# A change to a kernel

A Trainium2 kernel in raw Bass. Each change is traced through the code before it is run; then its result is given, and at the end why.

## The inputs

From the reference program:

~~~python
kernel_name = 'mk_xattn_ffn_d1_seqx_r8_0d5e2b'
~~~

The reference program's inputs, by name, type and shape:

~~~text
x: float32 [4, 256, 256]
ctx_512: float32 [4, 256, 64]
L0_xattn_W_k: float32 [64, 64]
L0_xattn_b_k: float32 [64]
L0_xattn_ln_gamma: float32 [256]
L0_xattn_ln_beta: float32 [256]
L0_ffn_router_w: float32 [32, 256]
L0_ffn_router_b: float32 [32]
L0_ffn_gate_w: float32 [32, 192, 256]
L0_ffn_up_w: float32 [32, 192, 256]
L0_ffn_down_w: float32 [32, 256, 192]
L0_ffn_shared_gate_w: float32 [192, 256]
L0_ffn_shared_up_w: float32 [192, 256]
L0_ffn_shared_down_w: float32 [256, 192]
~~~

## The kernel

This version passes the check below. Parts that the changes do not touch are left out, as marked.

~~~python
from contextlib import ExitStack
import concourse.bass as bass
from concourse import mybir
F32 = mybir.dt.float32
BF16 = mybir.dt.bfloat16
I32 = mybir.dt.int32
U32 = mybir.dt.uint32
ALU = mybir.AluOpType
ACT = mybir.ActivationFunctionType
AX = mybir.AxisListType
P = 128
B, S, H = 4, 256, 256
D = 64
NE, TOPK, I = 32, 4, 192
ROUTED_SCALE = 1.8
T = B * S
NT = T // P
TB = S // P
HALF = NT // 2
RSQRT_BITS = 0x5F3759DF
HC = H // P
GU = 2 * I
ROUTES = T * TOPK
PAIRS = NE // 2
PARTS = 4
PART_ROWS = P // PARTS
SPILL_PAIRS = 15
OFTEN = 2
LISTS_AFTER = 6
SPILL_SLOTS = 2 * SPILL_PAIRS * PARTS
TILES = NE + 2 * SPILL_PAIRS
SLOTS = 4
RING = 8
LEAD = 4
GROUP = 4
SHARED = NE
LATE = 24
BEFORE_ROWS = 4
I0, I1 = 128, 64
LN_EPS, SIM_EPS = 1e-5, 1e-6
SIM_SCALE = float(H) ** -0.5
def build(nc, x, xT, ctxT, wkT, bk, gamma, beta, routerT, router_b, w_gu, w_da, w_db, out):
    es = ExitStack()
    with es:
        def sb(name, shape, dt=F32):
            return es.enter_context(nc.sbuf_tensor(name, shape, dt))
        def pb(name):
            return es.enter_context(nc.psum_tensor(name, [P, 512], F32))
        def sem(name):
            return es.enter_context(nc.semaphore(name))
        rows_d = nc.dram_tensor("rows_d", [T, H], F32, kind="Internal").ap()
        y_d = nc.dram_tensor("y_d", [ROUTES + TILES * P, H], F32, kind="Internal").ap()
        wgu = sb("wgu", [P, (NE + 1) * HC * GU])
        wda = sb("wda", [P, (NE + 1) * H])
        wdb = sb("wdb", [P, PAIRS + 1, H])
        LAST = NE - 1
        W = HC * GU
        def space(room, first, end):
            at = [first]
            def take(parts, words, dt=F32):
                a = room[0:parts, at[0]:at[0] + words]
                at[0] += words
                assert at[0] <= end
                return a if dt == F32 else a.bitcast(dt)
            return take
        NC = NT * TOPK
        scratch = space(wgu, LATE * W, LAST * W)
        ctxT_s = scratch(D + 1, T)
        wkT_s = scratch(D + 1, D)
# ... lines 70 to 88 left out
        rows_b = held(P, NE)
        spilled = space(wgu, 0, 4 * W)
        spill_prod = spilled(P, NC * NE)
        eqj = spilled(P, NC * NE // 2, BF16)
# ... lines 93 to 101 left out
        slot_e = spilled(P, 1)
        passed = spilled(P, NE)
        oh3 = oh.rearrange("p (n e) -> p n e", n=NC)
        oh4 = oh.rearrange("p (k c e) -> p k c e", k=NT, c=TOPK)
        prod4 = prod.rearrange("p (k c e) -> p k c e", k=NT, c=TOPK)
        prod3 = prod.rearrange("p (n e) -> p n e", n=NC)
        spill_prod3 = spill_prod.rearrange("p (n e) -> p n e", n=NC)
        eqj3 = eqj.rearrange("p (n j) -> p n j", n=NC)
        lists4 = lists.rearrange("p (n v j) -> p n v j", n=NC, v=3)
        spill_list4 = spill_list.rearrange("p (n v j) -> p n v j", n=NC, v=3)
        eqr3 = eqr.rearrange("p (n r) -> p n r", n=NC)
        xres = sb("xres", [P, NT, H])
        xn = sb("xn", [P, NT, H])
        xnT = sb("xnT", [P, HC, T])
        z2 = xn
        spill_eqr3 = xnT.rearrange("p c t -> p (c t)").bitcast(BF16).rearrange("p (n r) -> p n r", n=NC)
        rt_w = sb("rt_w", [P, HC, NE])
        rt_b = sb("rt_b", [1, NE])
        ones_row = sb("ones_row", [1, P])
        ident = sb("ident", [P, P])
        lower = sb("lower", [P, P], BF16)
        ones = sb("ones", [P, P], BF16)
        iota_f = sb("iota_f", [P, P])
        iota_b = sb("iota_b", [P, P], BF16)
        pcol = sb("pcol", [P, 1])
        dummy = sb("dummy_row", [P, TILES])
        tile_no = sb("tile_no", [P, NT, TOPK], BF16)
        choice_no = sb("choice_no", [P, NT, TOPK], BF16)
        mv = sb("mv", [P, NT, 2])
        rs = sb("rs", [P, NT])
        rs_s = sb("rs_s", [P, NT])
# ... lines 133 to 160 left out
        ps_g = [pb(f"ps_g{n}") for n in range(2)]
        ps_h = [pb(f"ps_h{n}") for n in range(2)]
        ps_y = [pb(f"ps_y{n}") for n in range(2)]
# ... lines 164 to 187 left out
        dve_step, pool_step = sem("dve_step"), sem("pool_step")
        s_gu, s_silu, s_mul, s_hT, s_hTc, s_dn, s_sum = (
            sem(n) for n in ("s_gu", "s_silu", "s_mul", "s_hT", "s_hTc", "s_dn", "s_sum"))
        r_xT, r_xTc, r_gu, r_silu, r_mul, r_hT, r_hTc, r_dn, r_y = (
            sem(n) for n in ("r_xT", "r_xTc", "r_gu", "r_silu", "r_mul", "r_hT", "r_hTc", "r_dn", "r_y"))
# ... lines 193 to 195 left out
        def w_up(e, c):
            return wgu[:, (e * HC + c) * GU:(e * HC + c + 1) * GU]
        def w_up_all(e):
            return wgu[:, e * HC * GU:(e + 1) * HC * GU]
        def w_down0(e):
            return wda[:, e * H:(e + 1) * H]
        def w_down1(e):
            at = e % 2 * I1
            return wdb[at:at + I1, e // 2, :]
        def spill_down1(s, n):
            at = s % 2 * I1
            return wdb[at:at + I1, s // 2 % 2 * PARTS + n, :]
        shared_h = [h[:, n * I:(n + 1) * I] for n in range(2)]
        shared_hT0 = [hT[:, 2 * n * P:(2 * n + 1) * P] for n in range(2)]
        shared_hT1 = [hT[0:I1, (2 * n + 1) * P:(2 * n + 2) * P] for n in range(2)]
        h_first = [h[:, 0:I0], h[:, I0:2 * I0]]
        h_rest = [h[:, 2 * I0:2 * I0 + I1], h[:, 2 * I0 + I1:2 * I]]
        hT_first = [hT[:, 0:P], hT[:, P:2 * P]]
        hT_rest = [hT[0:I1, 2 * P:3 * P], hT[I1:2 * I1, 2 * P:3 * P]]
        def sim_bank(k):
            return (ps_g, ps_y, ps_x, ps_h)[k // 2][k % 2]
        def kvT_bank(b):
            return sim_bank(HALF + b)[0:D, 0:S]
        def kv_bank(b):
            return sim_bank(HALF + b)[:, S:S + TB * D]
        def oT_bank(b):
            return sim_bank(HALF + b)[0:D, 0:S]
        block = es.enter_context(nc.Block())
        @block.sync
        def _(sp):
            xv = x.rearrange("(k p) h -> p k h", p=P)
            sp.dma_start(ctxT_s[0:D, :], ctxT).then_inc(ctx_in, 16)
            sp.dma_start(wkT_s[0:D, :], wkT).then_inc(ctx_in, 16)
            sp.dma_start(wkT_s[D:D + 1, :], bk).then_inc(ctx_in, 16)
            for n in range(2):
                sp.dma_start(xnT[:, :, n * 512:(n + 1) * 512], xT[:, :, n * 512:(n + 1) * 512]).then_inc(xT_in[n], 16)
                if n == 0:
                    sp.dma_start(gam, gamma.to_broadcast([D, S])).then_inc(affine_in, 16)
                    sp.dma_start(xres[:, 0:4, :], xv[:, 0:4, :]).then_inc(x_in[0], 16)
                    sp.dma_start(bet, beta.to_broadcast([P, S])).then_inc(affine_in, 16)
            sp.dma_start(xres[:, 4:8, :], xv[:, 4:8, :]).then_inc(x_in[1], 16)
            sp.dma_start(rt_w[:, :, :], routerT).then_inc(router_in, 16)
            sp.dma_start(rt_b[:, :], router_b).then_inc(router_in, 16)
            by_pair = w_db[:, 0:NE * H].rearrange("i (m t h) -> i m t h", t=2, h=H)
            def load_group(g):
                a, b, done = g * GROUP, (g + 1) * GROUP, w_group[g]
                sp.dma_start(wgu[:, a * HC * GU:b * HC * GU], w_gu[:, a * HC * GU:b * HC * GU]).then_inc(done, 16)
                sp.dma_start(wda[:, a * H:b * H], w_da[:, a * H:b * H]).then_inc(done, 16)
                for t in range(2):
                    sp.dma_start(wdb[t * I1:(t + 1) * I1, a // 2:b // 2, :], by_pair[:, a // 2:b // 2, t, :]).then_inc(done, 16)
            sp.dma_start(w_up_all(SHARED), w_gu[:, SHARED * HC * GU:(SHARED + 1) * HC * GU]).then_inc(w_shared, 16)
            sp.dma_start(w_down0(SHARED), w_da[:, SHARED * H:(SHARED + 1) * H]).then_inc(w_shared, 16)
            sp.dma_start(w_down1(SHARED), w_db[:, SHARED * H:(SHARED + 1) * H]).then_inc(w_shared, 16)
            for g in range(BEFORE_ROWS):
                load_group(g)
# ... lines 251 to 257 left out
            for e in range(LATE, NE):
# ... lines 259 to 265 left out
                sp.dma_start(w_up_all(e), w_gu[:, e * HC * GU:(e + 1) * HC * GU]).then_inc(done, 16)
                sp.dma_start(w_down0(e), w_da[:, e * H:(e + 1) * H]).then_inc(done, 16)
                sp.dma_start(w_down1(e), w_db[:, e * H:(e + 1) * H]).then_inc(done, 16)
            def load_spill(s):
                slot = s % SLOTS
                for n in range(PARTS):
                    sp.wait_ge(r_dn, 2 * LISTS_AFTER + 4 + 2 * s + n // 2 if s < SLOTS else NE + s - SLOTS + 1)
                    a = PARTS * s + n
                    e = nc.sync.value_load(slot_ei[a:a + 1, 0:1], min_val=0, max_val=NE - 1)
                    sp.dma_start(w_up_all(PARTS * slot + n), w_gu[:, bass.ds(e * (HC * GU), HC * GU)]).then_inc(w_slot[slot], 16)
                    sp.dma_start(w_down0(PARTS * slot + n), w_da[:, bass.ds(e * H, H)]).then_inc(w_slot[slot], 16)
                    sp.dma_start(spill_down1(s, n), w_db[:, bass.ds(e * H, H)]).then_inc(w_slot[slot], 16)
            n_pairs = nc.sync.value_load(spills[0:1, 0:1], min_val=0, max_val=SPILL_PAIRS)
            def spill_loads(first, end):
                for q in range(first, end):
                    with sp.If(n_pairs > q):
                        load_spill(2 * q)
                        load_spill(2 * q + 1)
# ... lines 284 to 294 left out
            for q in range(4):
                sp.wait_ge(final, 2 * q + 2)
                sp.dma_start(ov[:, 2 * q:2 * q + 2, :], xres[:, 2 * q:2 * q + 2, :]).then_inc(out_done, 16)
            sp.wait_ge(out_done, 64)
        @block.gpsimd
        def _(pool):
# ... lines 301 to 315 left out
            g.iota(choice_no[:, :, :], pattern=[[0, NT], [1, TOPK]], base=1, channel_multiplier=0,
                   allow_small_or_imprecise_dtypes=True).then_inc(pool_const, 1)
            for b in range(B):
                pool.wait_ge(kv_copied, 2 * b + 1)
# ... lines 320 to 322 left out
            def values(hot, into):
                for n, number in ((1, tile_no), (2, choice_no)):
                    last = g.tensor_tensor(into[:, :, n, :], hot, number[:, :, :].rearrange("p k c -> p (k c)").unsqueeze(2)
                                           .to_broadcast([P, NC, NE]), ALU.mult)
                return last
            pool.wait_ge(oh_ready, 2)
            values(oh3, lists4).then_inc(values_pool, 1)
            def gather(j):
                g.indirect_dma_start(xg[j % RING], None, rows_d, bass.IndirectOffsetOnAxis(ap=idx[:, j:j + 1], axis=0)).then_inc(
                    gathered[j % RING], 16)
            def scatter(j):
                pool.wait_ge(r_y, j + 1)
                g.indirect_dma_start(y_d, bass.IndirectOffsetOnAxis(ap=to[:, j:j + 1], axis=0), y[:, j % 4, :], None).then_inc(
                    scattered[j % 4], 16)
            def pair(m):
                scatter(2 * m)
                scatter(2 * m + 1)
                gather(2 * (m + LEAD))
                gather(2 * (m + LEAD) + 1)
# ... lines 342 to 355 left out
            def spill_pairs(first, end):
                for q in range(first, end):
                    with pool.If(n_pairs > q):
                        pair(PAIRS + q)
# ... lines 360 to 363 left out
        def _(act):
            a = nc.scalar
            a.preload_act_table_set("natural_log_exp_and_others")
            def copy_kv(b):
                act.wait_ge(kv_done, b + 1)
                a.activation(kvT[:, b, 0, :], kvT_bank(b), ACT.Copy, scale=1.0 / S).then_inc(kv_copied, 1)
                a.activation(kv[:, b * TB * D:(b + 1) * TB * D], kv_bank(b), ACT.Copy, scale=1.0 / S).then_inc(kv_copied, 1)
            def copy_outT(b):
                act.wait_ge(oT_done, b + 1)
                a.activation(outT[:, b * S:(b + 1) * S], oT_bank(b), ACT.Copy).then_inc(oT_copied, 1)
            def square(k):
                act.wait_ge(sim_done, k + 1)
                a.activation(z2[:, k, :], sim_bank(k)[:, 0:S], ACT.Square, accum_out=sq_sum[:, 0, k:k + 1]).then_inc(sq_done, 1)
            def guess_sim(n):
                cols = slice(n * HALF, (n + 1) * HALF)
                act.wait_ge(sim_arg, n + 1)
                a.activation(logs[:, 0, cols], arg[:, 0, cols], ACT.Ln).then_inc(sim_log, 1)
                act.wait_ge(sim_log, n + 1)
                a.activation(rs_s[:, cols], logs[:, 0, cols], ACT.Exp, scale=-0.5).then_inc(sim_guess, 1)
            def exponential(k):
                act.wait_ge(z_ready, k + 1)
                a.activation(z2[:, k, :], z2[:, k, :], ACT.Exp, bias=nmax[:, k:k + 1],
                             accum_out=esum[:, k:k + 1]).then_inc(exp_done, 1)
            def deviation(k):
                act.wait_ge(x2_added, k + 1)
                a.activation(xn[:, k, :], xres[:, k, :], ACT.Square, bias=less_mean[:, k:k + 1],
                             accum_out=sq_sum[:, 1, k:k + 1]).then_inc(dev_done, 1)
            def guess_row(n):
                cols = slice(n * HALF, (n + 1) * HALF)
                act.wait_ge(dev_done, (n + 1) * HALF)
                a.activation(logs[:, 1, cols], sq_sum[:, 1, cols], ACT.Ln, scale=1.0 / H, bias=eps_row[:, :]).then_inc(row_log, 1)
                act.wait_ge(row_log, n + 1)
                a.activation(rs[:, cols], logs[:, 1, cols], ACT.Exp, scale=-0.5).then_inc(row_guess, 1)
            def copy_xT(k):
                act.wait_ge(xT_done, k + 1)
                a.activation(xnT[:, :, k * P:(k + 1) * P], ps_x[k % 2][:, 0:HC * P].rearrange("p (c t) -> p c t", c=HC),
                             ACT.Copy).then_inc(xT_copied, 1)
            def copy_logits(k):
                act.wait_ge(logit_done, k + 1)
                a.activation(logits[:, k, :], ps_h[k % 2][:, 0:NE], ACT.Copy).then_inc(logit_copied, 1)
            def shared_silu(s):
                act.wait_ge(s_gu, s + 1)
                if s >= 2:
                    act.wait_ge(s_mul, s - 1)
                a.activation(sg[:, s % 2, :], ps_g[s % 2][:, 0:I], ACT.Silu).then_inc(s_silu, 1)
            def shared_copy(s):
                act.wait_ge(s_hT, s + 1)
                a.activation(shared_hT0[s % 2], ps_h[s % 2][:, 0:P], ACT.Copy)
                a.activation(shared_hT1[s % 2], ps_h[s % 2][0:I1, P:2 * P], ACT.Copy).then_inc(s_hTc, 1)
            copy_kv(0)
            copy_kv(1)
# ... lines 415 to 452 left out
            copy_xT(3)
            copy_logits(1)
            copy_logits(2)
            copy_logits(3)
            a.preload_act_table_set("silu_and_others")
            shared_silu(0)
            copy_xT(4)
            copy_xT(5)
            copy_logits(4)
            copy_xT(6)
            copy_logits(5)
            copy_xT(7)
            copy_logits(6)
            copy_logits(7)
            shared_silu(1)
            for s in range(NT):
                shared_copy(s)
                if s + 2 < NT:
                    shared_silu(s + 2)
            def copy_rows_T(j):
                act.wait_ge(r_xT, j + 1)
                a.activation(xgT[:, j % 2, :, :], ps_x[j % 2][:, 0:HC * P].rearrange("p (c t) -> p c t", c=HC), ACT.Copy).then_inc(r_xTc, 1)
            def silu(j):
                act.wait_ge(r_gu, j + 1)
                if j >= 2:
                    act.wait_ge(r_mul, j - 1)
                a.activation(sg[:, j % 2, :], ps_g[j % 2][:, 0:I], ACT.Silu).then_inc(r_silu, 1)
            def pair(m):
                silu(2 * m)
                silu(2 * m + 1)
                act.wait_ge(r_hT, 2 * m + 1)
                a.activation(hT_first[0], ps_h[0][:, 0:P], ACT.Copy).then_inc(r_hTc, 1)
                copy_rows_T(2 * m + 2)
                act.wait_ge(r_hT, 2 * m + 2)
                a.activation(hT[:, P:3 * P], ps_h[1][:, 0:2 * P], ACT.Copy).then_inc(r_hTc, 1)
                copy_rows_T(2 * m + 3)
            copy_rows_T(0)
            copy_rows_T(1)
            for m in range(PAIRS):
                pair(m)
            act.wait_ge(spill_ready, 1)
            n_pairs = a.value_load(spills[0:1, 0:1], min_val=0, max_val=SPILL_PAIRS)
            def spill_pairs(first, end):
                for q in range(first, end):
                    with act.If(n_pairs > q):
                        pair(PAIRS + q)
            spill_pairs(0, OFTEN)
            with act.If(n_pairs > OFTEN):
                spill_pairs(OFTEN, SPILL_PAIRS)
            act.wait_ge(top_ready, 1)
            a.activation(w4[:, :, :], w4[:, :, :], ACT.Exp).then_inc(wexp_done, 1)
        @block.tensor
        def _(pe):
            t = nc.tensor
            def project(b):
                pe.wait_ge(ctx_centred, b + 1)
                t.matmul(kvT_bank(b), wkT_s, ctxT_s[:, b * S:(b + 1) * S], start=True, stop=True)
                for c in range(TB):
                    k = b * TB + c
                    last = t.matmul(kv_bank(b)[:, c * D:(c + 1) * D], ctxT_s[:, k * P:(k + 1) * P], wkT_s, start=True, stop=True)
                last.then_inc(kv_done, 1)
            def attend(b):
                if b % 2 == 0:
                    pe.wait_ge(xT_in[b // 2], 16)
                pe.wait_ge(kv_copied, 2 * b + 2)
                for c in range(TB):
                    k = TB * b + c
                    last = t.matmul(oT_bank(b), kv[:, k * D:(k + 1) * D], xnT[:, c, b * S:(b + 1) * S],
                                    start=(c == 0), stop=(c == TB - 1))
                last.then_inc(oT_done, 1)
            def similarity(b):
                pe.wait_ge(oT_copied, b + 1)
                pe.wait_ge(kvT_scaled, b + 1)
                for k in range(TB * b, TB * b + TB):
                    t.matmul(sim_bank(k)[:, :], outT[:, k * P:(k + 1) * P], kvT[:, b, :, :].rearrange("p g s -> p (g s)"),
                             start=True, stop=True).then_inc(sim_done, 1)
            def transpose_x(k):
                pe.wait_ge(x2_ready, k + 1)
                if k >= 2:
                    pe.wait_ge(xT_copied, k - 1)
                for c in range(HC):
                    last = t.transpose(ps_x[k % 2][:, c * P:(c + 1) * P], xn[:, k, c * P:(c + 1) * P], ident[:, :])
                last.then_inc(xT_done, 1)
            def route(k):
                pe.wait_ge(xT_copied, k + 1)
                if k == 0:
                    pe.wait_ge(router_in, 32)
                if k >= 2:
                    pe.wait_ge(logit_copied, k - 1)
                for c in range(HC):
                    t.matmul(ps_h[k % 2][:, 0:NE], xnT[:, c, k * P:(k + 1) * P], rt_w[:, c, :], start=(c == 0), stop=False)
                t.matmul(ps_h[k % 2][:, 0:NE], ones_row[:, :], rt_b[:, :], start=False, stop=True).then_inc(logit_done, 1)
            def warm(count):
                for _ in range(count):
                    t.matmul(sim_bank(0)[:, 0:P], ones[:, :], ones[:, :], start=True, stop=True)
            pe.wait_ge(pool_const, 1)
            warm(40)
            pe.wait_ge(ctx_in, 48)
            project(0)
            project(1)
            attend(0)
            project(2)
            similarity(0)
            attend(1)
            project(3)
            similarity(1)
            attend(2)
            similarity(2)
            attend(3)
            similarity(3)
            def shared_up(s):
                if s >= 2:
                    pe.wait_ge(s_mul, s - 1)
                for c in range(HC):
                    last = t.matmul(ps_g[s % 2][:, 0:GU], xnT[:, c, s * P:(s + 1) * P], w_up(SHARED, c),
                                    start=(c == 0), stop=(c == HC - 1))
                last.then_inc(s_gu, 1)
            def shared_transpose(s):
                pe.wait_ge(s_mul, s + 1)
                pe.wait_ge(logit_copied, NT)
                t.transpose(ps_h[s % 2][:, 0:P], shared_h[s % 2][:, 0:I0], ident[:, :])
                t.transpose(ps_h[s % 2][0:I1, P:2 * P], shared_h[s % 2][:, I0:I], ident[:, :]).then_inc(s_hT, 1)
            def shared_down(s):
                pe.wait_ge(s_hTc, s + 1)
                if s >= 2:
                    pe.wait_ge(s_sum, s - 1)
                t.matmul(ps_y[s % 2][:, 0:H], shared_hT0[s % 2], w_down0(SHARED), start=True, stop=False)
                t.matmul(ps_y[s % 2][:, 0:H], shared_hT1[s % 2], w_down1(SHARED), start=False, stop=True).then_inc(s_dn, 1)
            def rank():
                pe.wait_ge(picked_ready, 1)
                pe.wait_ge(xT_copied, NT)
                ranks = ps_x[0][:, 0:NT * NE].rearrange("p (k e) -> p k e", k=NT)
                t.matmul(ranks, lower[:, :], picked, start=True, stop=False)
                for n in range(1, NT):
                    t.matmul(ranks[:, n:NT, :], ones[:, :], picked[:, 0:NT - n, :], start=False, stop=(n == NT - 1))
                for k in range(NT):
                    last = t.matmul(ps_x[0][:, NT * NE:(NT + 1) * NE], ones[:, :], picked[:, k, :], start=(k == 0), stop=(k == NT - 1))
                last.then_inc(rank_done, 1)
            def make_lists():
                pe.wait_ge(values_pool, 1)
                pe.wait_ge(values_dve, 1)
                for n in range(NC):
                    pe.wait_ge(eqr_ready, n + 1)
                    last = t.matmul(ps_x[1][:, 0:3 * NE], eqr3[:, n, :], lists4[:, n, :, :], start=(n == 0), stop=(n == NC - 1))
                last.then_inc(idx_done, 1)
            def make_spill_lists():
                pe.wait_ge(spill_values_pool, 1)
                pe.wait_ge(spill_values_dve, 1)
                pe.wait_ge(spill_eqr, 1)
                pe.wait_ge(r_xTc, 2 * LISTS_AFTER + 2)
                for n in range(NC):
                    last = t.matmul(ps_x[1][:, HC * P:HC * P + 3 * NE], spill_eqr3[:, n, :], spill_list4[:, n, :, :], start=(n == 0), stop=(n == NC - 1))
                last.then_inc(spill_idx_done, 1)
            for k in range(HALF + 1):
                if k < HALF:
                    if k == 0:
                        pe.wait_ge(sim_read, NT)
                    transpose_x(k)
                if k >= 1:
                    route(k - 1)
            pe.wait_ge(w_shared, 48)
            shared_up(0)
            shared_up(1)
            for k in range(HALF, NT + 1):
                if k < NT:
                    transpose_x(k)
                if k > HALF:
                    route(k - 1)
            for s in range(NT):
                shared_transpose(s)
                if s == 2:
                    rank()
                if s == 5:
                    make_lists()
                if s + 2 < NT:
                    shared_up(s + 2)
                shared_down(s)
            def rows_T(j):
                pe.wait_ge(gathered[j % RING], 16 * (j // RING + 1))
                if j >= 2:
                    pe.wait_ge(r_xTc, j - 1)
                if j == 2 * LISTS_AFTER + 3:
                    pe.wait_ge(spill_idx_read, 1)
                for c in range(HC):
                    last = t.transpose(ps_x[j % 2][:, c * P:(c + 1) * P], xg[j % RING][:, c * P:(c + 1) * P], ident[:, :])
                last.then_inc(r_xT, 1)
            def up(j):
                pe.wait_ge(r_xTc, j + 1)
                if j >= 2:
                    pe.wait_ge(r_mul, j - 1)
                for c in range(HC):
                    last = t.matmul(ps_g[j % 2][:, 0:GU], xgT[:, j % 2, c, :], w_up(j, c), start=(c == 0), stop=(c == HC - 1))
                last.then_inc(r_gu, 1)
            def spill_up(j):
                s = j - NE
                slot = s % SLOTS
                pe.wait_ge(w_slot[slot], 48 * PARTS * (s // SLOTS + 1))
                pe.wait_ge(r_xTc, j + 1)
                pe.wait_ge(r_mul, j - 1)
                for c in range(HC):
                    for n in range(PARTS):
                        rows = slice(n * PART_ROWS, (n + 1) * PART_ROWS)
                        last = t.matmul(ps_g[j % 2][rows, 0:GU], xgT[:, j % 2, c, rows], w_up(PARTS * slot + n, c),
                                        start=(c == 0), stop=(c == HC - 1), tile_position=(0, n * PART_ROWS))
                last.then_inc(r_gu, 1)
            def down(m):
                for n in range(2):
                    j = 2 * m + n
                    pe.wait_ge(r_hTc, j + 1)
                    if m >= 1:
                        pe.wait_ge(r_y, j - 1)
                    t.matmul(ps_y[n][:, 0:H], hT_first[n], w_down0(j), start=True, stop=False)
                for n in range(2):
                    t.matmul(ps_y[n][:, 0:H], hT_rest[n], w_down1(2 * m + n), start=False, stop=True).then_inc(r_dn, 1)
            def spill_down(m):
                for n in range(2):
# ... lines 669 to 672 left out
                    for part in range(PARTS):
                        rows = slice(part * PART_ROWS, (part + 1) * PART_ROWS)
                        t.matmul(ps_y[n][rows, 0:H], hT_first[n][:, rows], w_down0(PARTS * slot + part), start=True, stop=False, tile_position=(0, part * PART_ROWS))
                for n in range(2):
                    for part in range(PARTS):
                        rows = slice(part * PART_ROWS, (part + 1) * PART_ROWS)
                        last = t.matmul(ps_y[n][rows, 0:H], hT_rest[n][:, rows], spill_down1(2 * m + n - NE, part), start=False, stop=True, tile_position=(n * I1, part * PART_ROWS))
                    last.then_inc(r_dn, 1)
            def pair(m, spill):
                a, b = 2 * m, 2 * m + 1
                (spill_up if spill else up)(a)
                (spill_up if spill else up)(b)
                pe.wait_ge(r_mul, a + 1)
                t.transpose(ps_h[0][:, 0:P], h_first[0], ident[:, :]).then_inc(r_hT, 1)
                rows_T(a + 2)
                rows_T(b + 2)
                pe.wait_ge(r_mul, b + 1)
                t.transpose(ps_h[1][:, 0:P], h_first[1], ident[:, :])
                t.transpose(ps_h[1][:, P:2 * P], h[:, 2 * I0:2 * I], ident[:, :]).then_inc(r_hT, 1)
                (spill_down if spill else down)(m)
            pe.wait_ge(s_sum, NT)
            pe.wait_ge(rank_read, 1)
            pe.wait_ge(idx_read, 1)
            rows_T(0)
            rows_T(1)
            for m in range(PAIRS):
                if 2 * m >= LATE:
                    pe.wait_ge(w_pair[m - LATE // 2], 96)
                elif m % 2 == 0:
                    pe.wait_ge(w_group[m // 2], 64)
                pair(m, False)
                if m == LISTS_AFTER - 1:
                    make_spill_lists()
            pe.wait_ge(spill_ready, 1)
            n_pairs = t.value_load(spills[0:1, 0:1], min_val=0, max_val=SPILL_PAIRS)
            def spill_pairs(first, end):
                for q in range(first, end):
                    with pe.If(n_pairs > q):
                        pair(PAIRS + q, True)
            spill_pairs(0, OFTEN)
            with pe.If(n_pairs > OFTEN):
                spill_pairs(OFTEN, SPILL_PAIRS)
        @block.vector
        def _(dve):
            v = nc.vector
            steps = [0]
            def step_of(ins):
                steps[0] += 1
                ins.then_inc(dve_step, 1)
                return steps[0]
            def link(ins):
                dve.wait_ge(dve_step, step_of(ins))
            link(v.memset(ctxT_s[D:D + 1, :], 1.0))
            v.memset(ones_row[:, :], 1.0)
            v.memset(eps_row[:, :], LN_EPS)
            done = {}
            def keep(name, ins):
                done[name] = step_of(ins)
            def after(name):
                dve.wait_ge(dve_step, done[name])
            def sum_ctx(b):
                keep(("sum", b), v.tensor_reduce(ctx_sum[:, b:b + 1], ctxT_s[:, b * S:(b + 1) * S], AX.X, ALU.add, negate=True))
            def centre_ctx(b):
                after(("sum", b))
                v.tensor_scalar(ctxT_s[:, b * S:(b + 1) * S], ctxT_s[:, b * S:(b + 1) * S], float(S), ctx_sum[:, b:b + 1],
                                ALU.mult, ALU.add).then_inc(ctx_centred, 1)
            def columns(n):
                return slice(n * HALF, (n + 1) * HALF)
            def moments(n):
                dve.wait_ge(x_in[n], 16)
                for k in range(n * HALF, (n + 1) * HALF):
                    keep(("stats", k), v.bn_stats(stats[:, k, :], xres[:, k, :]))
                for k in range(n * HALF, (n + 1) * HALF):
                    after(("stats", k))
                    keep(("mv", k), v.bn_aggr(mv[:, k, :], stats[:, k, :]))
                after(("mv", n * HALF + HALF - 1))
                keep(("eps", n), v.tensor_scalar(eps_x[:, columns(n)], mv[:, columns(n), 1:2].rearrange("p k o -> p (k o)"),
                                                 SIM_EPS * H, SIM_EPS * H * LN_EPS, ALU.mult, ALU.add))
                keep(("less_mean", n), v.tensor_scalar(less_mean[:, columns(n)], mv[:, columns(n), 0:1].rearrange("p k o -> p (k o)"),
                                                       -1.0, -1.0 / S, ALU.mult, ALU.add))
            def sim_argument(n):
                dve.wait_ge(sq_done, (n + 1) * HALF)
                after(("eps", n))
                v.scalar_tensor_tensor(arg[:, 0, columns(n)], sq_sum[:, 0, columns(n)], 1.0 / S, eps_x[:, columns(n)],
                                       ALU.mult, ALU.add).then_inc(sim_arg, 1)
            def newton(stage, n, y0):
                a, b = arg[:, stage, columns(n)], part[:, stage, columns(n)]
                link(v.scalar_tensor_tensor(b, y0, -0.5, y0, ALU.mult, ALU.mult))
                link(v.tensor_tensor(b, b, a, ALU.mult))
                link(v.scalar_tensor_tensor(y0, b, 1.5, y0, ALU.add, ALU.mult))
            def sim_rsqrt(n):
                dve.wait_ge(sim_guess, n + 1)
                newton(0, n, rs_s[:, columns(n)])
            def scores(k):
                keep(("z", k), v.scalar_tensor_tensor(z2[:, k, :], sim_bank(k)[:, S:2 * S], rs_s[:, k:k + 1], bet, ALU.mult, ALU.add))
                dve.sem_inc(sim_read, 1)
            def highest(k):
                after(("z", k))
                v.tensor_reduce(nmax[:, k:k + 1], z2[:, k, :], AX.X, ALU.max, negate=True).then_inc(z_ready, 1)
            def inverse_sums(n):
                dve.wait_ge(exp_done, (n + 1) * HALF)
                link(v.reciprocal(rsum[:, columns(n)], esum[:, columns(n)]))
            def add_attention(k):
                v.scalar_tensor_tensor(xres[:, k, :], z2[:, k, :], rsum[:, k:k + 1], xres[:, k, :], ALU.mult, ALU.add).then_inc(x2_added, 1)
            def row_rsqrt(n):
                dve.wait_ge(dev_done, (n + 1) * HALF)
                link(v.tensor_scalar(arg[:, 1, columns(n)], sq_sum[:, 1, columns(n)], 1.0 / H, LN_EPS, ALU.mult, ALU.add))
                dve.wait_ge(row_guess, n + 1)
                newton(1, n, rs[:, columns(n)])
            def normalise(k):
                v.tensor_scalar(xn[:, k, :], xres[:, k, :], less_mean[:, k:k + 1], rs[:, k:k + 1], ALU.add, ALU.mult).then_inc(x2_ready, 1)
            def top_values(k):
                dve.wait_ge(logit_copied, k + 1)
                keep(("top", k), v.max(top[:, k, :], logits[:, k, :]))
            def top_experts(k):
                after(("top", k))
                keep(("topi", k), v.max_index(topi[:, k, :], top[:, k, :], logits[:, k, :]))
            def one_hot(n):
                after(("topi", (n + 1) * HALF - 1))
                link(v.tensor_copy(idxf[:, columns(n), :], topi[:, columns(n), 0:TOPK]))
                half = slice(n * NC // 2, (n + 1) * NC // 2)
                v.tensor_tensor(oh3[:, half, :], iota_f[:, 0:NE].unsqueeze(1).to_broadcast([P, NC // 2, NE]),
                                idxf[:, columns(n), :].rearrange("p k c -> p (k c)").unsqueeze(2).to_broadcast([P, NC // 2, NE]),
                                ALU.is_equal).then_inc(oh_ready, 1)
            def shared_product(s):
                dve.wait_ge(s_silu, s + 1)
                v.tensor_tensor(shared_h[s % 2], ps_g[s % 2][:, I:GU], sg[:, s % 2, :], ALU.mult).then_inc(s_mul, 1)
            def shared_sum(s):
                dve.wait_ge(s_dn, s + 1)
                v.tensor_tensor(xres[:, s, :], ps_y[s % 2][:, 0:H], xres[:, s, :], ALU.add).then_inc(s_sum, 1)
            dve.wait_ge(ctx_in, 48)
            sum_ctx(0)
            sum_ctx(1)
            centre_ctx(0)
            sum_ctx(2)
            centre_ctx(1)
            sum_ctx(3)
            centre_ctx(2)
            centre_ctx(3)
            moments(0)
            moments(1)
            dve.wait_ge(affine_in, 32)
            sim_argument(0)
            sim_rsqrt(0)
            scores(0)
# ... lines 818 to 872 left out
            dve.wait_ge(oh_ready, 2)
            link(v.tensor_tensor(twos, oh4[:, :, 0:2, :], oh4[:, :, 2:4, :], ALU.add))
            v.tensor_tensor(picked, twos[:, :, 0, :], twos[:, :, 1, :], ALU.add).then_inc(picked_ready, 1)
            shared_product(1)
            v.tensor_scalar(lists4[:, :, 0, :], oh3, pcol[:, :], None, ALU.mult).then_inc(values_dve, 1)
            shared_product(2)
            shared_sum(0)
            dve.wait_ge(rank_done, 1)
            ranks = ps_x[0][:, 0:NT * NE].rearrange("p (k e) -> p k e", k=NT)
            v.tensor_copy(total[:, :], ps_x[0][:, NT * NE:(NT + 1) * NE])
            link(v.tensor_tensor(prod4, oh4, ranks.unsqueeze(2).to_broadcast([P, NT, TOPK, NE]), ALU.mult))
            link(v.tensor_reduce(place[:, :], prod3, AX.X, ALU.add))
            dve.sem_inc(rank_read, 1)
            shared_product(3)
            shared_sum(1)
            def row_hot(n, column, done):
                v.tensor_scalar(eqr3[:, n, :], iota_b[:, :], column[:, n:n + 1], None, ALU.is_equal).then_inc(done, 1)
            for n in range(NC // 2):
                row_hot(n, place, eqr_ready)
            shared_product(4)
            shared_sum(2)
            for n in range(NC // 2, NC):
                row_hot(n, place, eqr_ready)
            shared_product(5)
            shared_sum(3)
            def scatter_rows(a, many):
                idx_a, idx_b = rows_a[:, 0:many], rows_b[:, 0:many]
                link(v.scalar_tensor_tensor(idx_a, found[:, 1, 0:many], float(TOPK * P), found[:, 0, 0:many], ALU.mult, ALU.add))
                link(v.scalar_tensor_tensor(idx_a, found[:, 2, 0:many], float(P), idx_a, ALU.mult, ALU.add))
                link(v.scalar_tensor_tensor(idx_b, found[:, 2, 0:many], 0.0, dummy[:, a:a + many], ALU.is_equal, ALU.mult))
                return v.scalar_tensor_tensor(to[:, a:a + many], idx_a, -float(P), idx_b, ALU.add, ALU.add)
            dve.wait_ge(idx_done, 1)
            link(v.tensor_copy(found, ps_x[1][:, 0:3 * NE].rearrange("p (v j) -> p v j", v=3)))
            dve.sem_inc(idx_read, 1)
            v.scalar_tensor_tensor(idx[:, 0:NE], found[:, 1, :], float(P), found[:, 0, :], ALU.mult, ALU.add).then_inc(idx_ready, 1)
            scatter_rows(0, NE).then_inc(to_ready, 1)
            shared_product(6)
            shared_sum(4)
            shared_sum(5)
            shared_product(7)
            shared_sum(6)
            shared_sum(7)
            def spill_starts():
                link(v.memset(pre[:, :, :], 0.0))
                link(v.tensor_scalar(over_i[:, :], total[:, :], float(PART_ROWS - 1 - P), None, ALU.add))
                link(v.tensor_scalar(over_i[:, :], over_i[:, :], 5, None, ALU.arith_shift_right))
                link(v.tensor_scalar(over_f[:, :], over_i[:, :], 0.0, None, ALU.max))
                link(v.tensor_copy(pre[:, 0, 16:], over_f[:, :]))
            def spill_starts_summed():
                for n in range(5):
                    a, b = n % 2, 1 - n % 2
                    link(v.tensor_tensor(pre[:, b, 16:], pre[:, a, 16:], pre[:, a, 16 - (1 << n):16 + NE - (1 << n)], ALU.add))
                link(v.tensor_tensor(base[:, :], incl, over_f[:, :], ALU.subtract))
                link(v.tensor_scalar(base[:, :], base[:, :], float(PART_ROWS), None, ALU.mult))
            def spill_experts():
                link(v.tensor_scalar(passed[:, :], incl, pcol[:, :], None, ALU.is_le))
                link(v.tensor_reduce(slot_e[:, :], passed[:, :], AX.X, ALU.add))
                link(v.tensor_scalar(slot_ei[:, :], slot_e[:, :], float(NE - 1), None, ALU.min))
                link(v.tensor_scalar(spills[:, :], pre[:, 1, 15 + NE:16 + NE], float(2 * PARTS - 1), None, ALU.add))
                v.tensor_scalar(spills[:, :], spills[:, :], 3, None, ALU.arith_shift_right).then_inc(spill_ready, 1)
            def starts_by_expert():
                link(v.tensor_tensor(spill_prod3, oh3, base[:, :].unsqueeze(1).to_broadcast([P, NC, NE]), ALU.mult))
            def starts():
                link(v.tensor_reduce(start_of[:, :], spill_prod3, AX.X, ALU.add))
                link(v.scalar_tensor_tensor(start_of[:, :], place[:, :], float(1 - P), start_of[:, :], ALU.add, ALU.add))
            def spill_places():
                link(v.scalar_tensor_tensor(start_of[:, :], place[:, :], float(P), start_of[:, :], ALU.is_ge, ALU.mult))
                link(v.tensor_scalar(place_i[:, 0, :], start_of[:, :], -1.0, None, ALU.add))
                v.tensor_scalar(place_i[:, 1, :], place_i[:, 0, :], P - 1, None, ALU.bitwise_and)
                link(v.tensor_scalar(place_i[:, 2, :], place_i[:, 0, :], 7, None, ALU.arith_shift_right))
                link(v.tensor_copy(place_f[:, :, :], place_i[:, 1:3, :]))
            def spill_tiles():
                link(v.tensor_tensor(eqj3, iota_b[:, 0:NE].unsqueeze(1).to_broadcast([P, NC, NE]),
                                     place_f[:, 1, :].unsqueeze(2).to_broadcast([P, NC, NE]), ALU.is_equal))
                dve.sem_inc(eqj_ready, 1)
            def spill_tokens():
                v.tensor_scalar(spill_list4[:, :, 0, :], eqj3, pcol[:, :], None, ALU.mult).then_inc(spill_values_dve, 1)
            def spill_rows(first, end):
                for n in range(first, end):
                    last = v.tensor_scalar(spill_eqr3[:, n, :], iota_b[:, :], place_f[:, 0, n:n + 1], None, ALU.is_equal)
                if end == NC:
                    last.then_inc(spill_eqr, 1)
            def spill_lists():
                dve.wait_ge(spill_idx_done, 1)
                link(v.tensor_copy(found, ps_x[1][:, HC * P:HC * P + 3 * NE].rearrange("p (v j) -> p v j", v=3)))
                dve.sem_inc(spill_idx_read, 1)
                v.scalar_tensor_tensor(idx[:, NE:TILES], found[:, 1, 0:TILES - NE], float(P), found[:, 0, 0:TILES - NE], ALU.mult, ALU.add)
                link(scatter_rows(NE, TILES - NE))
                dve.sem_inc(spill_idx_ready, 1)
            incl = pre[:, 1, 16:]
            def product(j):
                dve.wait_ge(r_silu, j + 1)
                n = j % 2
                v.tensor_tensor(h_first[n], ps_g[n][:, I:I + I0], sg[:, n, 0:I0], ALU.mult)
                v.tensor_tensor(h_rest[n], ps_g[n][:, I + I0:GU], sg[:, n, I0:I], ALU.mult).then_inc(r_mul, 1)
            def evict(j):
                dve.wait_ge(r_dn, j + 1)
                if j >= 4:
                    dve.wait_ge(scattered[j % 4], 16 * (j // 4))
                v.tensor_copy(y[:, j % 4, :], ps_y[j % 2][:, 0:H]).then_inc(r_y, 1)
            def products(m):
                product(2 * m)
                product(2 * m + 1)
            def evictions(m):
                evict(2 * m)
                evict(2 * m + 1)
            def pair(m):
                products(m)
                evictions(m)
# ... lines 982 to 1004 left out
            evictions(5)
            for m in range(LISTS_AFTER, PAIRS):
                products(m)
                if m == LISTS_AFTER:
                    spill_lists()
                evictions(m)
            dve.wait_ge(spill_ready, 1)
            n_pairs = v.value_load(spills[0:1, 0:1], min_val=0, max_val=SPILL_PAIRS)
            def spill_pairs(first, end):
                for q in range(first, end):
                    with dve.If(n_pairs > q):
                        pair(PAIRS + q)
            spill_pairs(0, OFTEN)
            with dve.If(n_pairs > OFTEN):
                spill_pairs(OFTEN, SPILL_PAIRS)
            link(v.tensor_tensor(w4[:, :, :], top[:, :, 0:TOPK], top[:, :, 0:1].to_broadcast([P, NT, TOPK]), ALU.subtract))
            dve.sem_inc(top_ready, 1)
            dve.wait_ge(wexp_done, 1)
            link(v.tensor_reduce(wsum[:, :], w4[:, :, :], AX.X, ALU.add))
            link(v.reciprocal(wsum[:, :], wsum[:, :]))
            link(v.scalar_tensor_tensor(w4[:, :, :], w4[:, :, :], ROUTED_SCALE,
                                        wsum[:, :].unsqueeze(2).to_broadcast([P, NT, TOPK]), ALU.mult, ALU.mult))
            def add_route(k, c):
                ins = v.scalar_tensor_tensor(xres[:, k, :], landing[:, k, c, :], w4[:, k, c:c + 1], xres[:, k, :], ALU.mult, ALU.add)
                return ins
            added = {}
            for q in range(NT // 2):
                for c in range(TOPK):
                    for k in (2 * q, 2 * q + 1):
                        if c == 0:
                            dve.wait_ge(y_in[k], 16)
                        else:
                            dve.wait_ge(dve_step, added[k])
                        if c < TOPK - 1:
                            added[k] = step_of(add_route(k, c))
                        else:
                            add_route(k, c).then_inc(final, 1)
def kernel(x, ctx_512, L0_xattn_W_k, L0_xattn_b_k, L0_xattn_ln_gamma, L0_xattn_ln_beta, L0_ffn_router_w,
           L0_ffn_router_b, L0_ffn_gate_w, L0_ffn_up_w, L0_ffn_down_w, L0_ffn_shared_gate_w,
           L0_ffn_shared_up_w, L0_ffn_shared_down_w):
    import numpy as np
    from concourse import bacc
    from concourse.bass_utils import run_bass_kernel_spmd
    def all_experts(routed, shared):
        return np.concatenate([np.asarray(routed), np.asarray(shared)[None]], axis=0)
    gate_up = np.concatenate([all_experts(L0_ffn_gate_w, L0_ffn_shared_gate_w),
                              all_experts(L0_ffn_up_w, L0_ffn_shared_up_w)], axis=1)
# ... lines 1052 to 1068 left out
    ins = [nc.dram_tensor(n, a.shape, mybir.dt.from_np(a.dtype), kind="ExternalInput").ap() for n, a in arrays.items()]
    out = nc.dram_tensor("out", (T, H), F32, kind="ExternalOutput").ap()
# ... lines 1071 to 1074 left out
~~~

## The check

Each version is built for the chip and then run in the instruction-level simulator with its race detector on. The run must end, and the outputs must be finite and agree with the reference within bounds. A version can fail by a data race, a semaphore race, a deadlock, NaN or inf, wrong values, a read of memory that it has not written, or a refusal by the build. The simulator fills memory that was never written with NaN and refuses most reads of bytes that still belong to an earlier tile.

## Change 1, to the kernel above

~~~diff
--- before.py
+++ after.py
@@ -35,6 +35,7 @@
 GROUP = 4
 SHARED = NE
 LATE = 24
+EARLY = 4
 BEFORE_ROWS = 4
 I0, I1 = 128, 64
 LN_EPS, SIM_EPS = 1e-5, 1e-6
@@ -114,7 +115,7 @@
         xn = sb("xn", [P, NT, H])
         xnT = sb("xnT", [P, HC, T])
         z2 = xn
-        spill_eqr3 = xnT.rearrange("p c t -> p (c t)").bitcast(BF16).rearrange("p (n r) -> p n r", n=NC)
+        spill_eqr3 = wgu[:, 4 * W:4 * W + NC * P // 2].bitcast(BF16).rearrange("p (n r) -> p n r", n=NC)
         rt_w = sb("rt_w", [P, HC, NE])
         rt_b = sb("rt_b", [1, NE])
         ones_row = sb("ones_row", [1, P])
@@ -212,6 +213,8 @@
         h_rest = [h[:, 2 * I0:2 * I0 + I1], h[:, 2 * I0 + I1:2 * I]]
         hT_first = [hT[:, 0:P], hT[:, P:2 * P]]
         hT_rest = [hT[0:I1, 2 * P:3 * P], hT[I1:2 * I1, 2 * P:3 * P]]
+        def shared_out(s):
+            return (ps_y if s < EARLY else ps_g)[s % 2][:, 0:H]
         def sim_bank(k):
             return (ps_g, ps_y, ps_x, ps_h)[k // 2][k % 2]
         def kvT_bank(b):
@@ -465,9 +468,9 @@
             copy_logits(6)
             copy_logits(7)
             shared_silu(1)
-            for s in range(NT):
+            for s in range(EARLY):
                 shared_copy(s)
-                if s + 2 < NT:
+                if s + 2 < EARLY:
                     shared_silu(s + 2)
             def copy_rows_T(j):
                 act.wait_ge(r_xT, j + 1)
@@ -499,6 +502,12 @@
             spill_pairs(0, OFTEN)
             with act.If(n_pairs > OFTEN):
                 spill_pairs(OFTEN, SPILL_PAIRS)
+            shared_silu(EARLY)
+            shared_silu(EARLY + 1)
+            for s in range(EARLY, NT):
+                shared_copy(s)
+                if s + 2 < NT:
+                    shared_silu(s + 2)
             act.wait_ge(top_ready, 1)
             a.activation(w4[:, :, :], w4[:, :, :], ACT.Exp).then_inc(wexp_done, 1)
         @block.tensor
@@ -561,7 +570,9 @@
             attend(3)
             similarity(3)
             def shared_up(s):
-                if s >= 2:
+                if s >= EARLY + 2:
+                    pe.wait_ge(s_sum, s - 1)
+                elif s >= 2:
                     pe.wait_ge(s_mul, s - 1)
                 for c in range(HC):
                     last = t.matmul(ps_g[s % 2][:, 0:GU], xnT[:, c, s * P:(s + 1) * P], w_up(SHARED, c),
@@ -576,8 +587,8 @@
                 pe.wait_ge(s_hTc, s + 1)
                 if s >= 2:
                     pe.wait_ge(s_sum, s - 1)
-                t.matmul(ps_y[s % 2][:, 0:H], shared_hT0[s % 2], w_down0(SHARED), start=True, stop=False)
-                t.matmul(ps_y[s % 2][:, 0:H], shared_hT1[s % 2], w_down1(SHARED), start=False, stop=True).then_inc(s_dn, 1)
+                t.matmul(shared_out(s), shared_hT0[s % 2], w_down0(SHARED), start=True, stop=False)
+                t.matmul(shared_out(s), shared_hT1[s % 2], w_down1(SHARED), start=False, stop=True).then_inc(s_dn, 1)
             def rank():
                 pe.wait_ge(picked_ready, 1)
                 pe.wait_ge(xT_copied, NT)
@@ -618,13 +629,13 @@
                     transpose_x(k)
                 if k > HALF:
                     route(k - 1)
-            for s in range(NT):
+            for s in range(EARLY):
                 shared_transpose(s)
-                if s == 2:
+                if s == 1:
                     rank()
-                if s == 5:
+                if s == EARLY - 1:
                     make_lists()
-                if s + 2 < NT:
+                if s + 2 < EARLY:
                     shared_up(s + 2)
                 shared_down(s)
             def rows_T(j):
@@ -690,7 +701,7 @@
                 t.transpose(ps_h[1][:, 0:P], h_first[1], ident[:, :])
                 t.transpose(ps_h[1][:, P:2 * P], h[:, 2 * I0:2 * I], ident[:, :]).then_inc(r_hT, 1)
                 (spill_down if spill else down)(m)
-            pe.wait_ge(s_sum, NT)
+            pe.wait_ge(s_sum, EARLY)
             pe.wait_ge(rank_read, 1)
             pe.wait_ge(idx_read, 1)
             rows_T(0)
@@ -712,6 +723,13 @@
             spill_pairs(0, OFTEN)
             with pe.If(n_pairs > OFTEN):
                 spill_pairs(OFTEN, SPILL_PAIRS)
+            shared_up(EARLY)
+            shared_up(EARLY + 1)
+            for s in range(EARLY, NT):
+                shared_transpose(s)
+                shared_down(s)
+                if s + 2 < NT:
+                    shared_up(s + 2)
         @block.vector
         def _(dve):
             v = nc.vector
@@ -799,7 +817,7 @@
                 v.tensor_tensor(shared_h[s % 2], ps_g[s % 2][:, I:GU], sg[:, s % 2, :], ALU.mult).then_inc(s_mul, 1)
             def shared_sum(s):
                 dve.wait_ge(s_dn, s + 1)
-                v.tensor_tensor(xres[:, s, :], ps_y[s % 2][:, 0:H], xres[:, s, :], ALU.add).then_inc(s_sum, 1)
+                v.tensor_tensor(xres[:, s, :], shared_out(s), xres[:, s, :], ALU.add).then_inc(s_sum, 1)
             dve.wait_ge(ctx_in, 48)
             sum_ctx(0)
             sum_ctx(1)
@@ -889,11 +907,9 @@
                 v.tensor_scalar(eqr3[:, n, :], iota_b[:, :], column[:, n:n + 1], None, ALU.is_equal).then_inc(done, 1)
             for n in range(NC // 2):
                 row_hot(n, place, eqr_ready)
-            shared_product(4)
             shared_sum(2)
             for n in range(NC // 2, NC):
                 row_hot(n, place, eqr_ready)
-            shared_product(5)
             shared_sum(3)
             def scatter_rows(a, many):
                 idx_a, idx_b = rows_a[:, 0:many], rows_b[:, 0:many]
@@ -906,12 +922,6 @@
             dve.sem_inc(idx_read, 1)
             v.scalar_tensor_tensor(idx[:, 0:NE], found[:, 1, :], float(P), found[:, 0, :], ALU.mult, ALU.add).then_inc(idx_ready, 1)
             scatter_rows(0, NE).then_inc(to_ready, 1)
-            shared_product(6)
-            shared_sum(4)
-            shared_sum(5)
-            shared_product(7)
-            shared_sum(6)
-            shared_sum(7)
             def spill_starts():
                 link(v.memset(pre[:, :, :], 0.0))
                 link(v.tensor_scalar(over_i[:, :], total[:, :], float(PART_ROWS - 1 - P), None, ALU.add))
@@ -1017,6 +1027,8 @@
             spill_pairs(0, OFTEN)
             with dve.If(n_pairs > OFTEN):
                 spill_pairs(OFTEN, SPILL_PAIRS)
+            shared_product(EARLY)
+            shared_product(EARLY + 1)
             link(v.tensor_tensor(w4[:, :, :], top[:, :, 0:TOPK], top[:, :, 0:1].to_broadcast([P, NT, TOPK]), ALU.subtract))
             dve.sem_inc(top_ready, 1)
             dve.wait_ge(wexp_done, 1)
@@ -1027,6 +1039,10 @@
             def add_route(k, c):
                 ins = v.scalar_tensor_tensor(xres[:, k, :], landing[:, k, c, :], w4[:, k, c:c + 1], xres[:, k, :], ALU.mult, ALU.add)
                 return ins
+            for s in range(EARLY, NT):
+                shared_sum(s)
+                if s + 2 < NT:
+                    shared_product(s + 2)
             added = {}
             for q in range(NT // 2):
                 for c in range(TOPK):
~~~

### Trace

1. Hunks in diff order.
   - `EARLY = 4` is added.
   - `spill_eqr3` moves from `xnT` to `wgu[:, 4*W : 4*W + NC*P//2]`.
   - `shared_out(s)` is `ps_y` for s < 4 and `ps_g` for s >= 4, columns 0:H.
   - ACT: the early loop is cut to s = 0..3. Silu 4 and 5 and a loop over 4..7 come after the spill pairs and before `act.wait_ge(top_ready, 1)`.
   - PE `shared_up`: for s >= 6 it waits on `s_sum` instead of `s_mul`.
   - PE `shared_down`: its output is `shared_out(s)`.
   - PE early loop: s = 0..3, with `rank()` at s == 1 and `make_lists()` at s == 3.
   - PE: the wait before the routed rows becomes `s_sum >= 4`.
   - PE: the shared phase for 4..7 is added at the end.
   - DVE `shared_sum`: it reads `shared_out(s)`.
   - DVE: products and sums 4..7 are removed from the early part. Products 4 and 5 come after the spill pairs, and sums 4..7 with products 6 and 7 come after `add_route` is defined.

2. Bytes of the new `spill_eqr3`. W = 2*384 = 768, so the view starts at word 3072. It takes 32*128/2 = 2048 words and ends at 5120. Expert 4 begins at 3072 and expert 6 ends at 5376, so the view lies over experts 4, 5 and 6. As BF16 it has 4096 elements, which matches `(n r)` with n = 32, r = 128. It meets `spilled` (0..3072) only at the boundary.

3. Is the new view overwritten before PE reads it? `load_spill(1)` refills experts 4..7 and first waits for `r_dn >= 2*6+4+2 = 18`. `make_spill_lists()` is issued after pair 5, ahead of pair 8, which produces `r_dn` 18. The Trainium skill's TensorE page says that matmuls start and complete in program order, so the reads finish first. The other side is whether `spill_rows` writes after `up(6)` has read its weights. That depends on DVE calls in the left-out lines 982 to 1004, so it stays open.

4. Early phase, does moving `rank()` stall it?
   - PE order: T0 (s_mul 1), up2, down0, T1 (s_mul 2), rank, up3, down1, T2, down2, T3, make_lists, down3.
   - DVE order: `picked_ready` precedes `shared_product(1)`. Then come product 2, sum 0, `dve.wait_ge(rank_done, 1)`, product 3, sum 1, 16 row_hots, sum 2, 16 row_hots, sum 3.
   - T1 needs s_mul 2, which is after picked, so rank can run.
   - make_lists needs `eqr_ready` 32. The last row_hots follow sum 2 (s_dn 3 from down2) and precede sum 3, so they need nothing from down3.
   - down3 waits `s_sum >= 2`, supplied by sum 1.
   - ACT does silu 0, 1, copy 0, silu 2, copy 1, silu 3, copy 2, copy 3, each fed in turn.
   The early phase runs through, with `s_mul` = `s_sum` = `s_dn` = 4.

5. Start of the routed pairs. `pe.wait_ge(s_sum, EARLY)` is met at 4. Sum 3 follows product 3 on DVE, and shared_down(3) had already waited for `s_hTc` 4. So ps_g, ps_y and ps_h are free of early readers. `silu(0)` writes `sg[:, 0, :]` after r_gu 1, which follows that wait, so product 2 has read its copy.

6. Entry to the late phase. `shared_up(4)` takes the elif branch and waits `s_mul >= 3`, already true. Its target ps_g[0] was last read by a routed product, and PE has passed `pe.wait_ge(r_mul, b + 1)` in the last pair, so nothing still reads that bank. `shared_silu(4)` waits s_gu 5 and s_mul 3. `shared_product(4)` waits s_silu 5 and overwrites h[:, 0:192]. The routed transposes of h precede shared_up(4) on PE, so they are complete. The h slots close.

7. Does `shared_out(4)` = ps_g[0] collide with its readers? `shared_down(4)` follows `shared_transpose(4)`, which waits `s_mul >= 5`. Product 4 has therefore read 192:384, and silu 4 precedes product 4. The next writer is `shared_up(6)`, guarded by `pe.wait_ge(s_sum, s - 1)`, that is s_sum >= 5, which only `shared_sum(4)` can bring about. Memory is ordered. The new wait needs a producer that can run, so the three queues follow.

8. Late queues.
   - PE: up4, up5, T4 (s_mul 5), down4 (s_hTc 5, s_sum 3), up6 (s_sum 5), T5, down5, up7 (s_sum 6), T6, down6, T7, down7.
   - ACT: silu4, silu5, copy4, silu6 (s_gu 7), copy5, silu7, copy6, copy7, then `act.wait_ge(top_ready, 1)`, then the Exp with `.then_inc(wexp_done, 1)`.
   - DVE: product4, product5, the w4 subtract, `dve.sem_inc(top_ready, 1)`, `dve.wait_ge(wexp_done, 1)`, wsum, reciprocal, w4 scaling, then sum4, product6, sum5, product7, sum6, sum7.

9. Run by hand with s_gu = s_mul = s_sum = 4 at entry.
   - PE up4 and up5 give s_gu 6.
   - ACT silu4 and silu5 give s_silu 6. Its s_mul needs are 3 and 4, both met.
   - DVE products 4 and 5 give s_mul 6, then top_ready 1, and DVE waits for wexp_done 1.
   - PE T4 gives s_hT 5, ACT copy4 gives s_hTc 5, and PE down4 gives s_dn 5.
   - PE reaches up6 and waits for s_sum 5. The value is 4.
   - ACT reaches silu6, `act.wait_ge(s_gu, s + 1)` with s = 6, that is 7. The value is 6.
   - DVE is at wexp_done 1. The value is 0.

10. Can anything break that state? s_sum is incremented only in `shared_sum`, and sum4 lies behind `dve.wait_ge(wexp_done, 1)`. wexp_done is incremented only by the Exp, which lies behind silu6 in the ACT stream. s_gu 7 comes only from up6, behind s_sum 5. Each engine has its own stream and cannot pass a blocked wait. The cycle is DVE on ACT, ACT on PE, PE on DVE. None of these lines is inside an `If`, so the number of spill pairs does not matter. GpSimd and SP have no printed increment of the three semaphores.

11. Remaining places. Would add_route read xres from shared_sum(6) unordered? add_route(6, 0) comes at q = 3, after waits on `added[...]` of q = 0, whose instructions are later than sum7 on DVE, so that read is covered. The weights of SHARED (index 32, and wdb row block 16) are outside spill slots 0..15. Landing loads (lines 284 to 294) and the waits of `spill_down` (lines 669 to 672) are left out and not guessed at.

12. Weighing. The one place left open is the write time of `spill_rows` against `up(4)` to `up(6)`. It could only be a race if the hidden calls come too early. The cycle at up6, silu6 and the `wexp_done` wait is certain on every schedule that gets there: s_sum stays at 4, s_gu at 6 and wexp_done at 0. The forecast is that the run stops with PE, ACT and DVE waiting on each other.

Verdict before the run: it deadlocks (chance of passing: 2 in 100).

### Result

The version deadlocked.

~~~text
DeadlockException: Deadlock detected!
simulate(): machine quiescent with 16 timeline(s) still parked — deadlock:
  Core 0: DVE waits for ACT, ACT waits for PE, PE waits for DVE.
  The program has branches, so an instruction said to be still to come may never run.
  Core 0: DVE is stuck at I-6621 (TensorReduce, kernel.py:1035): wexp_done (Sem148) is 0 and must be >= 1. ACT I-4069 (Activation, kernel.py:512) would add 1, but comes 11 instructions after I-4054, where ACT is stuck.
  Core 0: ACT is stuck at I-4054 (EventSemaphore, just before kernel.py:411): s_gu (Sem171) is 6 and must be >= 7. PE I-5786 (Matmult, kernel.py:578) would add 1, but comes 1 instruction after I-5785, where PE is stuck; 1 more instruction would add to it.
  Core 0: PE is stuck at I-5785 (Matmult, kernel.py:578): s_sum (Sem177) is 4 and must be >= 5. DVE I-6628 (TensorTensor, kernel.py:820) would add 1, but comes 4 instructions after I-6621, where DVE is stuck; 3 more instructions would add to it.
  Core 0: PL is stuck at I-6718 (EventSemaphore, just
~~~

## Trying a fix

Steps 9 and 10 already found this fault. The message repeats their state: DVE at `wexp_done` 0 of 1, ACT at `s_gu` 6 of 7, PE at `s_sum` 4 of 5. The repair runs the late sums before the `wexp_done` wait, so `s_sum` can rise; ACT keeps its order. The PL line is cut.

~~~diff
--- before.py
+++ after.py
@@ -1032,4 +1032,8 @@
             link(v.tensor_tensor(w4[:, :, :], top[:, :, 0:TOPK], top[:, :, 0:1].to_broadcast([P, NT, TOPK]), ALU.subtract))
             dve.sem_inc(top_ready, 1)
+            for s in range(EARLY, NT):
+                shared_sum(s)
+                if s + 2 < NT:
+                    shared_product(s + 2)
             dve.wait_ge(wexp_done, 1)
             link(v.tensor_reduce(wsum[:, :], w4[:, :, :], AX.X, ALU.add))
@@ -1040,8 +1044,4 @@
                 ins = v.scalar_tensor_tensor(xres[:, k, :], landing[:, k, c, :], w4[:, k, c:c + 1], xres[:, k, :], ALU.mult, ALU.add)
                 return ins
-            for s in range(EARLY, NT):
-                shared_sum(s)
-                if s + 2 < NT:
-                    shared_product(s + 2)
             added = {}
             for q in range(NT // 2):
~~~

Sum 4 now needs only down4, and it frees up6, silu6 and product 6; sum 5 does the same for up7. ACT then reaches the Exp, with `top_ready` already 1. The linked `wsum` steps lie between the last sum and `add_route`, so `xres` stays ordered. The risk left is the left-out calls: `spill_rows` may write over experts 4 to 6 too early, and the place of `landing` is not printed. That keeps the chance below certainty. Chance of passing: 73 in 100.

The patched version passed the check.

The run confirms that the ring is gone and that no second fault shows in the check; the patched version was not run on a chip. The patch cures the fault and keeps the late shared phase. On DVE the `w4` steps from the `wexp_done` wait on now come after the late sums. By the code, moving ACT's `top_ready` wait and Exp to just after `shared_silu(EARLY + 1)` would also break the ring (not run).

## Why change 1 failed

A wait on another queue is safe only if its producer does not stand, through any chain of queues, behind that same wait. Before the change all the shared sums came ahead of the routed pairs, so none stood behind the `w4` handshake, and `shared_up` waited only for products. The new sum wait in `shared_up` must stay, since the late outputs lie in ps_g. The rule comes from the code and the message. The Trainium skill's architecture page gives each engine its own instruction stream, synchronised only through semaphores, so a chip would hang too (not run).

The trace in hindsight. The forecast was right, by the real cause. Steps 8 to 10 decided it and hold: the three late queues were written out and run to the state that the message reports. Step 3 left open whether `spill_rows` writes experts 4 to 6 before their up matmuls have read them, since those calls are left out; step 11 left out the landing loads and the `spill_down` waits. Step 12 calls the first of these the one place left open, which overlooks those of step 11. The deadlock does not settle the landing loads, whose readers, the `add_route` calls, stand behind the wait where DVE is stuck. The patched version keeps the same `spill_eqr3` placement, and its pass clears it for the check only.

To carry over. When work is moved within its queues, or a wait is added or changed, write out each queue's order and follow every wait to its producer, including unrelated handshakes, such as `top_ready` and `wexp_done`, that now stand between them.
